# A change to a kernel

A Trainium2 kernel in raw Bass. Each change is traced through the code before it is run; then its result is given, and at the end why.

## The inputs

The reference program's inputs, by name, type and shape:

~~~text
x: float32 [2, 1024, 256]
cond_1024: float32 [2, 256]
L0_attn_Wq: float32 [256, 256]
L0_attn_Wk: float32 [256, 256]
L0_attn_Wv: float32 [256, 256]
L0_attn_conv_q: float32 [256, 4]
L0_attn_conv_k: float32 [256, 4]
L0_attn_conv_v: float32 [256, 4]
L0_attn_Wb: float32 [256, 4]
L0_attn_fir_s: float32 [256, 3]
L0_attn_fir_m: float32 [256, 15]
L0_attn_fir_l: float32 [256, 64]
L0_attn_gW1: float32 [5376, 512]
L0_attn_gb1: float32 [512]
L0_attn_gW2: float32 [512, 20]
L0_attn_gb2: float32 [20]
L0_attn_log_tau: float32 [4]
L0_attn_eps_logit: float32 [4, 5]
L0_attn_norm_w: float32 [64]
L0_attn_Wo: float32 [256, 256]
L0_cond2_W: float32 [256, 512]
L0_cond2_b: float32 [256]
L0_cond2_alpha: float32 [256]
L0_ffn_gate_w: float32 [8, 256]
L0_ffn_gate_b: float32 [8]
L0_ffn_w1: float32 [8, 1024, 256]
L0_ffn_b1: float32 [8, 1024]
L0_ffn_w2: float32 [8, 256, 1024]
L0_ffn_b2: float32 [8, 256]
~~~

## The kernel

This version passes the check below. Parts that the changes do not touch are left out, as marked.

~~~python
from collections import namedtuple
from contextlib import ExitStack
import numpy as np
import concourse.bass as bass
from concourse import mybir
F32 = mybir.dt.float32
ALU = mybir.AluOpType
ACT = mybir.ActivationFunctionType
AX = mybir.AxisListType
P = 128
B, T, D = 2, 1024, 256
C = D // P
J = C * B
H, DV = 4, 64
NP = 5
NS = 4
SUB = 4
DT = 0.001
PER_DT = float(np.float32(1) / np.float32(DT))
KQ = 4
FIR = (3, 15, 64)
FPAD = max(FIR)
CH = 64
CHUNKS = T // CH
# ... lines 25 to 30 stand in the diff
class Shared:
    pass
def load_and_spike(nc, d, m):
    PARTS = 2
    TU = T // PARTS
    SU = TU * SUB
    UNITS = PARTS * J
    RING = J
    HALF = float(1.5 * 2 ** 23)
    I16 = mybir.dt.int16
    with ExitStack() as own:
        sb = lambda n, s, t=F32: own.enter_context(nc.sbuf_tensor("spike_" + n, s, t))
        sem = lambda n: m.early.enter_context(nc.semaphore("spike_" + n))
        v0 = sb("v0", [P, J])
        v_start = sb("v_start", [P, J])
        rate1 = [sb(f"rate1_{i}", [P, TU]) for i in range(2)]
        rate4 = [sb(f"rate4_{i}", [P, TU]) for i in range(2)]
        rate = [sb(f"rate{i}", [P, SU]) for i in range(RING)]
        line = [sb(f"line{i}", [P, SUB, TU]) for i in range(2)]
        volt = [sb(f"volt{i}", [P, SU]) for i in range(RING)]
        count = [sb(f"count{i}", [P, 2 + SU], I16) for i in range(RING)]
        over = [sb(f"over{i}", [P, 2 + SU], I16) for i in range(RING)]
        spikes = [sb(f"spikes{i}", [P, SU], I16) for i in range(RING)]
        outside = sb("outside", [P, SU], mybir.dt.bfloat16)
        bad = sb("bad", [P, 2 * UNITS])
        low = sb("low", [P, 1])
        mid = sb("mid", [P, 1])
        mid_up = sb("mid_up", [P, 1])
        found = own.enter_context(nc.sbuf_tensor("found", [P, 2], F32))
        found_int = own.enter_context(nc.sbuf_tensor("found_int", [1, 1], mybir.dt.int32))
        exact_v = sb("exact", [P, 5, J])
        pick = sb("pick", [P, 2 * P])
        W_TILES = NS * NP * H * DV // P
        W_CHUNK = 5
        CHUNKS = W_TILES // W_CHUNK
        wbuf = sb("wbuf", [P, 2, W_CHUNK, HF])
        w_bank = own.enter_context(nc.psum_tensor("w_bank", [P, HF], F32))
        bad_sum = own.enter_context(nc.psum_tensor("bad_sum", [P, 2 * UNITS], F32))
        (x_in, edge_set, w_used, started, rated, rated4, spread, summed, lined, rounded,
         counted, scanned2, flagged, recounted, corrected, scanned3, checked, spiked, joined,
         exact) = map(sem, (
             "x_in", "edge_set", "w_used", "started", "rated", "rated4", "spread", "summed",
             "lined", "rounded", "counted", "scanned2", "flagged", "recounted", "corrected", "scanned3", "checked",
             "spiked", "joined", "exact"))
        w_in = [sem(f"gate_w_in{i}") for i in range(2)]
        m.done_with = [x_in, edge_set, w_used, started, rated, rated4, spread, summed, lined, rounded, counted, scanned2,
                       flagged, recounted, corrected, scanned3, checked, spiked, joined, exact, *w_in]
        w_stat = d.gW1[D:, :].rearrange("(k p) n -> p k n", p=P)
        x_of = lambda u: m.xT[:, u % J, u // J * TU:(u // J + 1) * TU]
        block = own.enter_context(nc.Block())
        @block.sync
        def _(sp):
            for c in range(C):
                sp.dma_start(m.xT[:, c * B:(c + 1) * B, :], d.xT[c * P:(c + 1) * P]).then_inc(x_in, 16)
                sp.dma_start(v0[:, c * B:(c + 1) * B], d.condT[c * P:(c + 1) * P]).then_inc(x_in, 16)
            sp.dma_start(pick[:], d.c_pick).then_inc(x_in, 16)
            for ch in range(CHUNKS):
                if ch >= 2:
                    sp.wait_ge(w_used, ch - 1)
                sp.dma_start(wbuf[:, ch % 2], w_stat[:, ch * W_CHUNK:(ch + 1) * W_CHUNK, :]).then_inc(w_in[ch % 2], 16)
        @block.gpsimd
        def _(pool):
            for i in range(RING):
                nc.gpsimd.memset(count[i][:, 0:2], 0.0).then_inc(edge_set, 1)
                nc.gpsimd.memset(over[i][:, 0:2], 0.0).then_inc(edge_set, 1)
            nc.gpsimd.memset(low[:], -(1.0 - 2.0 ** -24)).then_inc(edge_set, 1)
            nc.gpsimd.memset(mid[:], -0.5).then_inc(edge_set, 1)
            nc.gpsimd.memset(mid_up[:], -0.5 + 2.0 ** -24).then_inc(edge_set, 1)
            pool.wait_ge(edge_set, 2 * RING + 3)
        @block.scalar
        def _(act):
            act.wait_ge(edge_set, 2 * RING + 3)
            act.wait_ge(x_in, 5 * 16)
            def slope(u):
                if u >= 2:
                    act.wait_ge(summed, u - 1)
                nc.scalar.activation(rate4[u % 2][:], x_of(u), ACT.Relu, scale=float(SUB * DT)).then_inc(rated4, 1)
            def widen(u):
                i = u % RING
                act.wait_ge(rated, u + 1)
                if u >= RING:
                    act.wait_ge(scanned3, u - RING + 1)
                nc.scalar.copy(rate[i][:].rearrange("p (t s) -> p t s", s=SUB),
# ... lines 114 to 125 left out
            def emit(u):
                part, j = divmod(u, J)
                act.wait_ge(corrected, u + 1)
                nc.scalar.activation(m.hs[:, j, part * TU:(part + 1) * TU],
# ... lines 130 to 152 left out
            act.wait_ge(w_used, CHUNKS)
            nc.scalar.copy(m.w1s[:], w_bank[:]).then_inc(w_used, 1)
            act.wait_ge(w_used, CHUNKS + 1)
            act.wait_ge(spiked, UNITS)
        @block.tensor
        def _(pe):
            pe.wait_ge(x_in, 5 * 16)
            for ch in range(CHUNKS):
                pe.wait_ge(w_in[ch % 2], 16 * (ch // 2 + 1))
                for i in range(W_CHUNK):
                    pair, a = divmod(ch * W_CHUNK + i, NS // 2)
                    at = P - 64 * a - pair
                    last = nc.tensor.matmul(w_bank[:], pick[:, at:at + P], wbuf[:, ch % 2, i, :],
                                            start=(ch == 0 and i == 0), stop=(ch == CHUNKS - 1 and i == W_CHUNK - 1))
# ... lines 167 to 170 left out
        def _(dve):
# ... lines 172 to 236 left out
            with dve.If(wrong > 0):
                nc.vector.tensor_copy(v, v0[:]).then_inc(exact, 1)
                with dve.Fori(0, T) as t:
                    for k in range(SUB):
                        at = t * (6 * SUB + 1) + (6 * k + 1)
                        dve.wait_ge(exact, at)
                        nc.vector.scalar_tensor_tensor(u, m.xT[:, :, bass.ds(t, 1)].rearrange("p j o -> p (j o)"),
# ... lines 244 to 254 left out
                    nc.vector.tensor_scalar(m.hs[:, :, bass.ds(t, 1)].rearrange("p j o -> p (j o)"), s, PER_DT, None,
                                            ALU.mult).then_inc(exact, 1)
            dve.wait_ge(joined, 4)
def project(nc, d, m):
    with ExitStack() as own:
        sb = lambda n, s: own.enter_context(nc.sbuf_tensor("proj_" + n, s, F32))
# ... lines 261 to 285 left out
        TILES = T // P
# ... lines 287 to 299 left out
        def _(pe):
# ... lines 301 to 308 left out
            for u, (i, j) in enumerate(UNITS):
# ... lines 310 to 312 left out
                for n in range(HALVES):
                    for k in range(C):
                        last = nc.tensor.matmul(pj[u % 2][:, n * N:(n + 1) * N], w[:, i, k, c * P:(c + 1) * P],
                                                m.hs[:, k * B + b, n * N:(n + 1) * N],
# ... lines 317 to 325 left out
            for a in range(B * TILES):
                b, i = divmod(a, TILES)
                for k in range(C):
                    last = nc.tensor.matmul(ps[:, a * H:(a + 1) * H], m.hs[:, k * B + b, i * P:(i + 1) * P], wb4[:, k, :],
# ... lines 330 to 337 left out
        def _(act):
# ... lines 339 to 347 left out
            for u in range(len(UNITS)):
# ... lines 349 to 351 left out
                nc.scalar.copy(pre[:, u % 2, KQ - 1:], pj[u % 2][:]).then_inc(pre_ready, 1)
# ... lines 353 to 392 left out
def fir(nc, d, m):
    TILES = B * T // P
    WINDOWS = B * CHUNKS
# ... lines 396 to 401 left out
    with ExitStack() as own:
        sb = lambda n, s: own.enter_context(nc.sbuf_tensor("fir_" + n, s, F32))
# ... lines 404 to 408 left out
        v_bank, y_bank, z_bank, s_bank = (
            [own.enter_context(nc.psum_tensor(f"fir_{n}_bank{i}", [P, N], F32)) for i in range(2)] for n in "vyzs")
        (taps_in, cleared, v_psum, vt_ready, short_step, short_ready, y_psum, y_ready, z_psum, z_ready, s_psum,
         s_ready, v_path) = map(sem, (
             "taps_in", "cleared", "v_psum", "vt_ready", "short_step", "short_ready", "y_psum", "y_ready", "z_psum",
             "z_ready", "s_psum", "s_ready", "v_path"))
        band_in = [sem(f"band_in{i}") for i in range(RING)]
        short = m.xT
# ... lines 417 to 433 left out
        def _(pool):
# ... lines 435 to 438 left out
            for b in range(B):
                nc.gpsimd.tensor_copy(m.path[:, b * T // P:(b + 1) * T // P, NP - 1, :],
                                      vt[:, b * CHUNKS:(b + 1) * CHUNKS, :].rearrange(
# ... lines 442 to 444 left out
        def _(pe):
            for i in range(V_BANKS):
                if i >= 2:
                    pe.wait_ge(vt_ready, i - 1)
                for w in range(2 * i, 2 * i + 2):
                    b, t0 = w // CHUNKS, w % CHUNKS * CH
                    for c in range(C):
                        at = w % 2 * D + c * P
                        last = nc.tensor.transpose(v_bank[i % 2][:, at:at + P], m.v[:, c * B + b, t0:t0 + P], m.eye[:])
# ... lines 454 to 466 left out
            def turned(n):
                pe.wait_ge(y_ready, n + 1)
                if n >= 2:
                    pe.wait_ge(z_ready, 4 * (n - 1))
# ... lines 471 to 474 left out
            def short_turned(i):
# ... lines 476 to 478 left out
                for a in range(2 * i, 2 * i + 2):
                    b, t0 = divmod(a * P, T)
                    for c in range(C):
                        at = a % 2 * D + c * P
                        last = nc.tensor.transpose(s_bank[i % 2][:, at:at + P], short[:, c * B + b, t0:t0 + P], m.eye[:])
# ... lines 484 to 492 left out
        def _(act):
            for i in range(V_BANKS):
                act.wait_ge(v_psum, i + 1)
                nc.scalar.copy(vt[:, 2 * i:2 * i + 2, :].rearrange("p w v -> p (w v)"),
                               v_bank[i % 2][:]).then_inc(vt_ready, 1)
            def short_out(i):
                act.wait_ge(s_psum, i + 1)
                nc.scalar.copy(m.path[:, 2 * i:2 * i + 2, 0, :],
                               s_bank[i % 2][:].rearrange("p (a v) -> p a v", v=D)).then_inc(s_ready, 1)
            for n in range(STEPS):
# ... lines 503 to 505 left out
                nc.scalar.copy(y[n % 2][:], y_bank[n % 2][:]).then_inc(y_ready, 1)
# ... lines 507 to 510 left out
        def _(dve):
# ... lines 512 to 524 left out
            for n in range(STEPS):
                dve.wait_ge(z_psum, n + 1)
                for f in range(2):
                    for half in range(2):
                        to = m.path[half * CH:(half + 1) * CH, :, LONG_AT[f], n * STEP:(n + 1) * STEP]
                        z = z_bank[n % 2][f * CH:(f + 1) * CH].rearrange("p (r q i h) -> p i r q h", r=PER, q=G, h=2)
                        nc.vector.tensor_copy(to.rearrange("p i (r q) -> p i r q", q=G),
                                              z[:, :, :, :, half]).then_inc(z_ready, 1)
            dve.wait_ge(z_ready, 4 * STEPS)
def attend(nc, d, m):
    HALF = CHUNKS // 2
# ... lines 536 to 538 left out
    with ExitStack() as own:
        sb = lambda n, s: own.enter_context(nc.sbuf_tensor("delta_" + n, s, F32))
# ... lines 541 to 548 left out
        tt = m.xT[:].rearrange("p j t -> p (j t)").rearrange("p (x i) -> p x i", i=CH)
# ... lines 550 to 575 left out
        def _(pe):
# ... lines 577 to 663 left out
            for n in range(CHUNKS):
                if n:
                    rest_k(n)
                if n + 1 < CHUNKS:
                    turned_k(n + 1)
                change(n)
                if n + 1 < CHUNKS:
# ... lines 671 to 673 left out
                if n < CHUNKS - 1:
# ... lines 675 to 683 left out
        def _(act):
            def raw_out(h):
                for g in range(RAWS):
                    act.wait_ge(raw_psum, h * RAWS + g + 1)
                    nc.scalar.copy(raw[h][:, g * PER:(g + 1) * PER, :].rearrange("p x t -> p (x t)"),
# ... lines 689 to 697 left out
            def low_out(h):
                for g in range(MIDS):
                    act.wait_ge(low_psum, h * MIDS + g + 1)
                    for e in range(2):
                        at = h * CJ + g * CJ // MIDS
                        nc.scalar.copy(tt[blk(e, 0), at:at + CJ // MIDS, BLK:],
# ... lines 704 to 712 left out
            for n in range(CHUNKS):
                i, half = divmod(n, 2)
                act.wait_ge(r_psum, n + 1)
                nc.scalar.copy(rest[n % 2][:], r_bank).then_inc(rest_ready, 1)
                if n + 1 < CHUNKS:
                    kt_out(n + 1)
                act.wait_ge(u_psum, n + 1)
                nc.scalar.copy(us[n % 2][:], u_bank).then_inc(us_ready, 1)
                if n < CHUNKS - 1:
                    act.wait_ge(s_psum, n + 1)
                    nc.scalar.copy(state[(n + 1) % 2][:], s_bank).then_inc(state_ready, 1)
                act.wait_ge(o_psum, n + 1)
                for e in range(2):
                    to = m.path[hd(half), :, NP - 2, :].rearrange("p (b i) (c e v) -> p i e c b v", b=B, c=C, e=2)[:, i, e]
                    nc.scalar.mul(to, o_bank[hd(e)].rearrange("p (c b) v -> p c b v", b=B), -1.0).then_inc(o_ready, 1)
                if n == HALF - 3:
                    mid_out(1)
                if n == HALF - 2:
                    low_out(1)
            act.wait_ge(o_ready, 2 * CHUNKS)
        @block.vector
        def _(dve):
            dve.wait_ge(upto_in, 16)
            GROW = 2 * (BLK - 1)
            def fetch(h):
                dve.wait_ge(raw_ready, RAWS * (h + 1))
                if h:
                    dve.wait_ge(inv_scaled, 1)
                for e in range(2):
                    for x in range(2):
                        nc.vector.transpose(below[blk(e, x)].rearrange("p i q -> p i q"),
                                            raw[h][blk(e, x), :, x * BLK:(x + 1) * BLK].rearrange("p n i -> p i n")
                                            ).then_inc(moved, 1)
                nc.vector.transpose(beta[:], m.beta[:, h * HALF:(h + 1) * HALF, :].rearrange("p n j -> p (n j)")
                                    ).then_inc(moved, 1)
                if h:
                    dve.wait_ge(tt_ready, 4)
                    dve.wait_ge(top_ready, 2)
                nc.vector.memset(inv[:], 0.0).then_inc(set_, 1)
                dve.wait_ge(set_, 2 * h + 1)
                nc.vector.memset(inv[:].rearrange("p i c -> p (i c)")[:, ::BLK + 1], 1.0).then_inc(set_, 1)
                dve.wait_ge(moved, 5 * (h + 1))
                nc.vector.tensor_tensor(below[:], below[:], beta[:].unsqueeze(2).broadcast_to([P, BLK, BLK]),
                                        ALU.mult).then_inc(scaled, 1)
                dve.wait_ge(scaled, h + 1)
                dve.wait_ge(set_, 2 * h + 2)
            def grow(h, q):
                left, w = BLK - 1 - q, q + 1
                more = grown[:, 0:left * w].rearrange("p (i c) -> p i c", c=w)
                if q:
                    dve.wait_ge(inv_ready, h * (BLK - 1) + q)
                nc.vector.tensor_tensor(more, below[:, q + 1:, q].unsqueeze(2).broadcast_to([P, left, w]),
                                        inv[:, q, 0:w].unsqueeze(1).broadcast_to([P, left, w]), ALU.mult).then_inc(grown_ready, 1)
                dve.wait_ge(grown_ready, h * (BLK - 1) + q + 1)
                nc.vector.tensor_tensor(inv[:, q + 1:, 0:w], inv[:, q + 1:, 0:w], more, ALU.subtract).then_inc(inv_ready, 1)
            def send(h):
                dve.wait_ge(inv_ready, (h + 1) * (BLK - 1))
                nc.vector.tensor_tensor(inv[:], inv[:], beta[:].unsqueeze(1).broadcast_to([P, BLK, BLK]),
                                        ALU.mult).then_inc(inv_scaled, 1)
                dve.wait_ge(inv_scaled, h + 1)
                if h:
                    dve.wait_ge(mid_psum, MIDS)
                for e in range(2):
                    nc.vector.transpose(top[blk(e, 0)].rearrange("p n c -> p c n"),
                                        inv[blk(e, 0)].rearrange("p r c -> p c r")).then_inc(top_ready, 1)
                for e in range(2):
                    for x in range(2):
                        nc.vector.transpose(tt[blk(e, x), h * CJ:(h + 1) * CJ, x * BLK:(x + 1) * BLK].rearrange("p n r -> p r n"),
                                            inv[blk(e, x)]).then_inc(tt_ready, 1)
            def local(n):
                dve.wait_ge(l_psum, n + 1)
                nc.vector.tensor_tensor(loc[n % 2][:], l_bank, upto[:].unsqueeze(1).broadcast_to([P, J, CH]),
                                        ALU.mult).then_inc(loc_ready, 1)
            fetch(0)
            for q in range(BLK - 1):
                grow(0, q)
            send(0)
            local(0)
            fetch(1)
            SLICE = 8
            for n in range(1, CHUNKS):
                if n <= 4:
                    for q in range((n - 1) * SLICE, min(n * SLICE, BLK - 1)):
                        grow(1, q)
                if n == 4:
                    send(1)
                local(n)
# ... lines 800 to 815 stand in the diff
        nw = sb("nw", [P, 1])
        b2 = sb("gb2r", [P, PH])
        raw = sb("raw", [P, 2, PH])
        itau = sb("itau", [P, PH])
        eps = sb("eps", [P, PH])
        keep = sb("keep", [P, PH])
        tmp = sb("tmp", [P, 4, PH])
        lg = sb("lg", [P, TILES, H, NP])
        top = sb("top", [P, TILES * H])
        pr = [sb(f"pr{i}", [P, TILES, H, NP]) for i in range(2)]
        o = sb("o", [P, TILES, D])
# ... lines 827 to 833 stand in the diff
        names = ("g_in", "w1s_scaled", "gb1_in", "st_set", "small", "soft_exp", "x_in", "sq_ready",
                 "plain_sums", "sq_sums", "norm_ready", "st_psum", "st_ready", "hid_psum", "gelu_ready", "lg_psum",
                 "soft", "shifted", "exp_ready", "probs_ready", "weighted", "mixed", "squared", "ms_ready", "root_ready", "rs_ready",
# ... lines 837 to 843 stand in the diff
        def _(sp):
            sp.dma_start(w1h[:], d.gW1[0:D, :].rearrange("(c p) n -> p c n", p=P)).then_inc(s.g_in, 16)
            sp.dma_start(w2[:], d.gW2.rearrange("(f p) n -> p f n", p=P)).then_inc(s.g_in, 16)
            sp.dma_start(wo[:], d.Wo.rearrange("(c p) n -> p c n", p=P)).then_inc(s.g_in, 16)
            for h in range(P // DV):
                sp.dma_start(nw[h * DV:(h + 1) * DV, :], d.norm_w.unsqueeze(1)).then_inc(s.g_in, 16)
            sp.dma_start(b2[:], d.gb2.partition_broadcast(P)).then_inc(s.g_in, 16)
            sp.dma_start(raw[:, 0, 0:H], d.log_tau.partition_broadcast(P)).then_inc(s.g_in, 16)
            sp.dma_start(raw[:, 1, :], d.eps_logit.rearrange("h p -> (h p)").partition_broadcast(P)).then_inc(s.g_in, 16)
            for c in range(C):
                sp.dma_start(m.xT[:, c * B:(c + 1) * B, :], d.xT[c * P:(c + 1) * P]).then_inc(s.x_in, 16)
            sp.wait_ge(s.w1s_scaled, 1)
            sp.dma_start(m.w1s[31:32, :], d.gb1.unsqueeze(0)).then_inc(s.gb1_in, 16)
        @block.gpsimd
        def _(pool):
            for i in range(2):
                nc.gpsimd.memset(st[i][:], 0.0).then_inc(s.st_set, 1)
            pool.wait_ge(s.st_set, 2)
            for i in range(2):
                nc.gpsimd.memset(st[i][:, :, 31:32], 1.0).then_inc(s.st_set, 1)
            def weigh(a):
                n, k = divmod(a, TILES)
                x = path(a).rearrange("q p (h v) -> q p h v", v=DV)
                w = pr[n % 2][:, k].rearrange("q h p -> q p h").unsqueeze(3).broadcast_to([P, NP, H, DV])
                pool.wait_ge(s.probs_ready, n + 1)
                nc.gpsimd.tensor_tensor(x, x, w, ALU.mult).then_inc(s.weighted, 1)
            for a in range(CHUNKS * TILES):
                weigh(a)
        @block.scalar
        def _(act):
            act.wait_ge(s.small, 2)
            nc.scalar.activation(tmp[:, 1, 0:H], tmp[:, 0, 0:H], ACT.Exp, scale=-1.0).then_inc(s.soft_exp, 1)
            act.wait_ge(s.soft_exp, 1)
            nc.scalar.activation(tmp[:, 2, 0:H], tmp[:, 1, 0:H], ACT.Ln, bias=m.ones[:, 0:1]).then_inc(s.soft_exp, 1)
            act.wait_ge(s.g_in, LOADS * 16)
            nc.scalar.activation(tmp[:, 3, :], raw[:, 1, :], ACT.Sigmoid).then_inc(s.soft_exp, 1)
            def turn(a):
                if a >= 2:
                    act.wait_ge(s.sq_sums, a - 1)
# ... lines 883 to 892 stand in the diff
            def norm(n):
                act.wait_ge(s.sq_sums, TILES * (n + 1))
                nc.scalar.activation(st[n % 2][:, :, 96:96 + PH], st[n % 2][:, :, 32:32 + PH], ACT.Sqrt,
                                     bias=m.tiny[:]).then_inc(s.norm_ready, 1)
            def root(n):
                act.wait_ge(s.ms_ready, n + 1)
                nc.scalar.activation(rs[:], ms[:], ACT.Sqrt, bias=m.eps5[:], scale=1.0 / DV).then_inc(s.root_ready, 1)
            def turned_back(a):
                act.wait_ge(s.ot_psum, a + 1)
                k = a % TILES
                nc.scalar.copy(o_t[:, :, k * P:(k + 1) * P],
                               hid_bank[k % 2][:, 0:D].rearrange("p (c t) -> p c t", c=C)).then_inc(s.ot_ready, 1)
            for i in range(CHUNKS + 1):
                for k in range(TILES):
                    if i < CHUNKS:
                        turn(i * TILES + k)
                    if i and k == 1:
                        gelu(i - 1)
                    if i and k == 3:
                        expo(i - 1)
                if i:
                    root(i - 1)
                if i < CHUNKS:
                    norm(i)
                if i:
                    for k in range(TILES):
                        turned_back((i - 1) * TILES + k)
        @block.tensor
        def _(pe):
            def hidden(n):
                b, t0 = where(n)
                pe.wait_ge(s.norm_ready, n + 1)
                pe.wait_ge(s.plain_sums, TILES * (n + 1))
                for k in range(TILES):
                    last = nc.tensor.transpose(st_bank[:, k * P:(k + 1) * P], st[n % 2][:, k, :], m.eye[:])
                last.then_inc(s.st_psum, 1)
                for f in range(HF // P):
# ... lines 930 to 939 stand in the diff
                for k in range(TILES):
                    for f in range(HF // P):
                        last = nc.tensor.matmul(st_bank[:, k * PH:(k + 1) * PH], gel[:, f, k * P:(k + 1) * P], w2[:, f, :],
                                                start=(f == 0), stop=(f == HF // P - 1))
                last.then_inc(s.lg_psum, 1)
            def turn_back(a):
                k = a % TILES
                pe.wait_ge(s.on_ready, a // TILES + 1)
                if a >= 2:
                    pe.wait_ge(s.ot_ready, a - 1)
                for c in range(C):
                    last = nc.tensor.transpose(hid_bank[k % 2][:, c * P:(c + 1) * P], o[:, k, c * P:(c + 1) * P],
                                               m.eye[:])
                last.then_inc(s.ot_psum, 1)
            def out_proj(n):
                pe.wait_ge(s.ot_ready, TILES * (n + 1))
                for c in range(C):
# ... lines 957 to 963 stand in the diff
            pe.wait_ge(s.st_set, 4)
            pe.wait_ge(s.gb1_in, 16)
            pe.wait_ge(s.w1s_scaled, 2)
            for i in range(CHUNKS + 1):
                if i:
                    hidden(i - 1)
                    logits(i - 1)
                    for k in range(TILES):
                        turn_back((i - 1) * TILES + k)
                    out_proj(i - 1)
        @block.vector
        def _(dve):
            dve.wait_ge(s.g_in, LOADS * 16)
            nc.vector.tensor_scalar(m.w1s[0:96, :], m.w1s[0:96, :], 1.0 / DV, None, ALU.mult).then_inc(s.w1s_scaled, 1)
            nc.vector.tensor_scalar(wo[:].rearrange("p c n -> p (c n)"), wo[:].rearrange("p c n -> p (c n)"),
                                    nw[:], None, ALU.mult).then_inc(s.w1s_scaled, 1)
            nc.vector.tensor_scalar(tmp[:, 1, 0:H], raw[:, 0, 0:H], -1.0, None, ALU.mult).then_inc(s.small, 1)
            dve.wait_ge(s.small, 1)
            nc.vector.tensor_tensor(tmp[:, 0, 0:H], tmp[:, 1, 0:H], raw[:, 0, 0:H], ALU.max).then_inc(s.small, 1)
            dve.wait_ge(s.soft_exp, 2)
            nc.vector.scalar_tensor_tensor(raw[:, 0, 0:H], raw[:, 0, 0:H], 0.0, tmp[:, 2, 0:H], ALU.max,
                                           ALU.add).then_inc(s.small, 1)
            dve.wait_ge(s.small, 3)
            nc.vector.tensor_scalar(raw[:, 0, 0:H], raw[:, 0, 0:H], 0.5, None, ALU.add).then_inc(s.small, 1)
            dve.wait_ge(s.small, 4)
            nc.vector.reciprocal(tmp[:, 0, 0:H], raw[:, 0, 0:H]).then_inc(s.small, 1)
            dve.wait_ge(s.small, 5)
            by_head = lambda x: x.rearrange("p (h q) -> p h q", q=NP)
            nc.vector.tensor_copy(by_head(itau[:]), tmp[:, 0, 0:H].unsqueeze(2).broadcast_to([P, H, NP])).then_inc(s.small, 1)
            dve.wait_ge(s.soft_exp, 3)
            nc.vector.tensor_scalar(eps[:], tmp[:, 3, :], 0.2, None, ALU.mult).then_inc(s.small, 1)
            dve.wait_ge(s.small, 7)
            nc.vector.tensor_reduce(tmp[:, 1, 0:H], by_head(eps[:]), AX.X, ALU.add).then_inc(s.small, 1)
            dve.wait_ge(s.small, 8)
            nc.vector.tensor_scalar(tmp[:, 2, 0:H], tmp[:, 1, 0:H], -1.0, 1.0, ALU.mult, ALU.add).then_inc(s.small, 1)
            dve.wait_ge(s.small, 9)
            nc.vector.tensor_copy(by_head(keep[:]), tmp[:, 2, 0:H].unsqueeze(2).broadcast_to([P, H, NP])).then_inc(s.small, 1)
            dve.wait_ge(s.small, 10)
            dve.wait_ge(s.st_set, 4)
            dve.wait_ge(s.x_in, C * 16)
            def sums(a):
                n, k = divmod(a, TILES)
                x = path(a).rearrange("q p (h v) -> q (p h) v", v=DV)
                nc.vector.tensor_reduce(st[n % 2][:, k, 0:PH], x, AX.X, ALU.add)
                nc.vector.tensor_reduce(st[n % 2][:, k, 64:64 + PH], x, AX.X, ALU.add,
                                        apply_absolute_value=True).then_inc(s.plain_sums, 1)
                dve.wait_ge(s.sq_ready, a + 1)
                nc.vector.tensor_reduce(st[n % 2][:, k, 32:32 + PH],
                                        sq[:, a % 2].rearrange("q p (h v) -> q (p h) v", v=DV), AX.X,
                                        ALU.add).then_inc(s.sq_sums, 1)
            SOFT = 6
            def scores(n):
                rows = lambda x: x[:].rearrange("q t h p -> q t (h p)")
                each = lambda x: x[:].unsqueeze(1).broadcast_to([P, TILES, PH])
                flat = lg[:].rearrange("q t h p -> q (t h) p")
                dve.wait_ge(s.lg_psum, n + 1)
                nc.vector.tensor_tensor(rows(lg), st_bank[:, 0:TILES * PH].rearrange("p (t n) -> p t n", t=TILES),
                                        each(b2), ALU.add).then_inc(s.soft, 1)
                dve.wait_ge(s.soft, SOFT * n + 1)
                nc.vector.tensor_tensor(rows(lg), rows(lg), each(itau), ALU.mult).then_inc(s.soft, 1)
                dve.wait_ge(s.soft, SOFT * n + 2)
                nc.vector.tensor_reduce(top[:], flat, AX.X, ALU.max).then_inc(s.soft, 1)
                dve.wait_ge(s.soft, SOFT * n + 3)
                nc.vector.tensor_tensor(flat, flat, top[:].unsqueeze(2).broadcast_to([P, TILES * H, NP]),
                                        ALU.subtract).then_inc(s.shifted, 1)
            def probs(n):
                rows = lambda x: x[:].rearrange("q t h p -> q t (h p)")
                each = lambda x: x[:].unsqueeze(1).broadcast_to([P, TILES, PH])
                flat = lambda x: x[:].rearrange("q t h p -> q (t h) p")
                dve.wait_ge(s.exp_ready, n + 1)
                nc.vector.tensor_reduce(top[:], flat(lg), AX.X, ALU.add).then_inc(s.soft, 1)
                dve.wait_ge(s.soft, SOFT * n + 4)
                nc.vector.reciprocal(top[:], top[:]).then_inc(s.soft, 1)
                dve.wait_ge(s.soft, SOFT * n + 5)
                nc.vector.tensor_tensor(flat(lg), flat(lg), top[:].unsqueeze(2).broadcast_to([P, TILES * H, NP]),
                                        ALU.mult).then_inc(s.soft, 1)
                dve.wait_ge(s.soft, SOFT * n + 6)
                nc.vector.tensor_tensor(rows(lg), rows(lg), each(keep), ALU.mult).then_inc(s.shifted, 1)
                dve.wait_ge(s.shifted, 2 * n + 2)
                nc.vector.tensor_tensor(rows(pr[n % 2]), rows(lg), each(eps), ALU.add).then_inc(s.probs_ready, 1)
            def combine(a):
                n, k = divmod(a, TILES)
                dve.wait_ge(s.weighted, a + 1)
                if n:
                    dve.wait_ge(s.ot_psum, TILES * n)
                nc.vector.tensor_reduce(o[:, k, :], path(a).rearrange("q p c -> q c p"), AX.X,
                                        ALU.add).then_inc(s.mixed, 1)
            def squares(n):
                dve.wait_ge(s.mixed, TILES * (n + 1))
                nc.vector.tensor_tensor(o2[:], o[:], o[:], ALU.mult).then_inc(s.squared, 1)
                dve.wait_ge(s.squared, n + 1)
                nc.vector.tensor_reduce(ms[:], o2[:].rearrange("q t (h v) -> q (t h) v", v=DV), AX.X,
                                        ALU.add).then_inc(s.ms_ready, 1)
            def normed(n):
                dve.wait_ge(s.root_ready, n + 1)
                nc.vector.reciprocal(rs[:], rs[:]).then_inc(s.rs_ready, 1)
                dve.wait_ge(s.rs_ready, n + 1)
                x = o[:].rearrange("q t (h v) -> q (t h) v", v=DV)
                nc.vector.tensor_tensor(x, x, rs[:].unsqueeze(2).broadcast_to([P, TILES * H, DV]),
                                        ALU.mult).then_inc(s.on_ready, 1)
# ... lines 1064 to 1072 stand in the diff
                        sums(i * TILES + k)
                    if i and k == 2:
                        scores(i - 1)
                    if i and k == 3:
                        probs(i - 1)
                if i:
                    for k in range(TILES):
                        combine((i - 1) * TILES + k)
                    squares(i - 1)
                    normed(i - 1)
                    residual(i - 1)
            dve.wait_ge(s.z_ready, C * CHUNKS)
def recur(nc, d, m):
    SWEEPS, TOL = 8, 4e-6
    HALVES = T // N
    UNITS = B * HALVES * C
    ALL = SWEEPS * UNITS
    with ExitStack() as own:
        sb = lambda n, s: own.enter_context(nc.sbuf_tensor("recur_" + n, s, F32))
        sem = lambda n: m.whole.enter_context(nc.semaphore("recur_" + n))
        wg = sb("wg", [P, 2 * C, D])
        bias = sb("bias_g", [P, C])
        alpha = sb("alpha", [P, C])
        leak = sb("leak", [P, C])
        leak_neg = sb("leak_neg", [P, C])
        leak_j = sb("leak_j", [P, J])
        zw = sb("zw", [P, J, T])
        other = sb("h_other", [P, J, 1 + T])
        step = sb("step", [P, UNITS, N])
        rest = sb("rest", [P, UNITS, N])
        change = sb("change", [P, UNITS, N])
        worst = sb("worst", [P, UNITS])
        fine = sb("fine", [P, UNITS])
        found = sb("found5", [P, 2])
        one = sb("one_step", [P, 3, J])
        start = sb("h_start", [P, C, B])
        found_int = own.enter_context(nc.sbuf_tensor("found5_int", [1, 1], mybir.dt.int32))
        bank = [own.enter_context(nc.psum_tensor(f"r_bank{i}", [P, N], F32)) for i in range(8)]
        names = ("w_in", "ahead", "turned", "turned_out", "rows_out", "leaks", "zw_psum", "zw_ready", "h_ready", "a_psum", "g_ready", "gz_ready",
                 "u_ready", "f_ready", "sq_ready", "j_ready", "res_ready", "change_ready", "worst_ready",
                 "fine_ready", "fine_psum", "verdict", "seq_h", "seq_psum", "seq_a", "seq_g", "seq_u", "seq_hl")
        s = namedtuple("RecurSemaphores", names)(*(sem(n) for n in names))
        state = (m.h, other)
        RING = 4
        a_bank = bank[:RING]
        j_bank = bank[RING:]
        LAG_F, LAG_R, LAG_SCAN, LAG_ADD = 1, 1, 2, 3
        def unit(u):
            bn, c = divmod(u % UNITS, C)
            b, n = divmod(bn, HALVES)
            return b, n * N, c
        def before(u):
            b, t0, c = unit(u)
            return state[u // UNITS % 2][:, c * B + b, t0:t0 + N]
        def at(u):
            b, t0, c = unit(u)
            return state[u // UNITS % 2][:, c * B + b, 1 + t0:1 + t0 + N]
        def after(u):
            b, t0, c = unit(u)
            return state[(u // UNITS + 1) % 2][:, c * B + b, 1 + t0:1 + t0 + N]
        block = own.enter_context(nc.Block())
        @block.sync
        def _(sp):
            sp.dma_start(wg[:], d.wgT.rearrange("(k p) n -> p k n", p=P)).then_inc(s.w_in, 16)
            sp.dma_start(bias[:], d.bg).then_inc(s.w_in, 16)
            sp.dma_start(alpha[:], d.alpha).then_inc(s.w_in, 16)
            sp.dma_start(start[:], d.condT.rearrange("(c p) b -> p c b", p=P)).then_inc(s.w_in, 16)
            for i in range(UNITS):
                sp.wait_ge(s.turned_out, i + 1)
                sp.dma_start(m.z_rows[2 * i * P:2 * (i + 1) * P, :].rearrange("(a p) n -> p a n", p=P),
                             change[:, i, :].rearrange("p (a n) -> p a n", n=D)).then_inc(s.rows_out, 16)
            for e in range(E):
                sp.dma_start(m.w1[:, e], d.w1T[e].rearrange("(c p) n -> p c n", p=P)).then_inc(s.ahead, 16)
            sp.wait_ge(s.ahead, 16 * E)
        W_IN = 16 * 4
        @block.tensor
        def _(pe):
            for i in range(UNITS):
                for a in range(2 * i, 2 * i + 2):
                    b, t0 = divmod(a * P, T)
                    for c in range(C):
                        at_c = a % 2 * D + c * P
                        last = nc.tensor.transpose(bank[i][:, at_c:at_c + P], m.xT[:, c * B + b, t0:t0 + P], m.eye[:])
                last.then_inc(s.turned, 1)
            pe.wait_ge(s.w_in, W_IN)
            for u in range(UNITS):
                b, t0, c = unit(u)
                pe.wait_ge(s.turned_out, u + 1)
                for k in range(C):
                    last = nc.tensor.matmul(bank[u][:], wg[:, C + k, c * P:(c + 1) * P], m.xT[:, k * B + b, t0:t0 + N],
# ... lines 1163 to 1166 left out
            for u in range(ALL):
                b, t0, c = unit(u)
# ... lines 1169 to 1171 left out
                nc.tensor.matmul(out, m.eye[:], zw[:, c * B + b, t0:t0 + N], start=True, stop=False)
                pe.wait_ge(s.h_ready, u - u % C + C)
                for k in range(C):
                    last = nc.tensor.matmul(out, wg[:, k, c * P:(c + 1) * P],
                                            state[u // UNITS % 2][:, k * B + b, t0:t0 + N], start=False,
# ... lines 1177 to 1193 left out
        def _(act):
            act.wait_ge(s.w_in, W_IN)
            for u in range(UNITS):
                b, t0, c = unit(u)
                j = c * B + b
                nc.scalar.activation(m.h[:, j, 1 + t0:1 + t0 + N], m.xT[:, j, t0:t0 + N], ACT.Tanh,
                                     scale=0.5).then_inc(s.h_ready, 1)
            for u in range(UNITS):
                b, t0, c = unit(u)
                act.wait_ge(s.zw_psum, u + 1)
                nc.scalar.activation(zw[:, c * B + b, t0:t0 + N], bank[u][:], ACT.Identity,
# ... lines 1205 to 1255 left out
        def _(dve):
# ... lines 1257 to 1270 left out
            def argument(u):
                b, t0, c = unit(u)
                x = a_bank[u % RING][:]
                dve.wait_ge(s.g_ready, u + 1)
                nc.vector.tensor_tensor(x, x, m.xT[:, c * B + b, t0:t0 + N], ALU.mult).then_inc(s.gz_ready, 1)
                dve.wait_ge(s.gz_ready, u + 1)
                nc.vector.scalar_tensor_tensor(x, before(u), leak[:, c:c + 1], x, ALU.mult, ALU.add).then_inc(s.u_ready, 1)
            def solve(u):
                b, t0, c = unit(u)
                r = u % UNITS
                first = 0.0 if t0 == 0 else change[:, r - C, N - 1:N]
                dve.wait_ge(s.j_ready, u + 1)
                dve.wait_ge(s.res_ready, u + 1)
                if t0:
# ... lines 1285 to 1307 left out
            with dve.If(apart > 0):
                nc.vector.tensor_copy(one[:, 0, :], m.h[:, :, 0]).then_inc(s.seq_h, 1)
                at_t = lambda x, t: x[:, :, bass.ds(t, 1)].rearrange("p j o -> p (j o)")
                with dve.Fori(0, T) as t:
# ... lines 1312 to 1316 left out
                    nc.vector.tensor_tensor(one[:, 1, :], one[:, 1, :], at_t(m.xT, t), ALU.mult).then_inc(s.seq_u, 1)
# ... lines 1318 to 1321 left out
def experts(nc, d, m, out):
    TOK = B * T
    TILES = TOK // P
    K2 = EH // P
    with ExitStack() as own:
        sb = lambda n, s: own.enter_context(nc.sbuf_tensor("moe_" + n, s, F32))
# ... lines 1328 to 1335 left out
        before = sb("before", [P, P])
# ... lines 1337 to 1369 left out
        hid_bank = [own.enter_context(nc.psum_tensor(f"x_hid{i}", [P, N], F32)) for i in range(2)]
# ... lines 1371 to 1383 left out
        def tokens(x, a, c):
            b, t0 = divmod(a * P, T)
            off = x.shape[2] - T
            return x[:, c * B + b, off + t0:off + t0 + P]
# ... lines 1388 to 1434 left out
        def _(pe):
# ... lines 1436 to 1451 left out
            nc.tensor.matmul(hid_bank[0][:, 0:TILES * E], before[:], flat, start=True, stop=True)
            nc.tensor.matmul(hid_bank[1][:, 0:TILES * E], m.ones[:], flat, start=True, stop=True).then_inc(s.count_psum, 1)
# ... lines 1454 to 1470 left out
            def hidden(g, e):
                pe.wait_ge(s.xt_ready, g + 1)
                for n in range(EH // N):
                    if g:
                        pe.wait_ge(s.hid_ready, 2 * (g - 1) + n + 1)
                    for c in range(C):
                        last = nc.tensor.matmul(hid_bank[n][:], xt[:, c, :], m.w1[:, bass.ds(e, 1), c, n * N:(n + 1) * N].rearrange("p o n -> p (o n)"),
# ... lines 1478 to 1509 left out
        def _(act):
            for a in range(TILES):
# ... lines 1512 to 1514 left out
                nc.scalar.copy(row[:, a % RING, :], tr_bank[a % 2][:, 0:D]).then_inc(s.row_ready, 1)
# ... lines 1516 to 1527 left out
        def _(dve):
# ... lines 1529 to 1546 left out
            nc.vector.tensor_copy(total[:], hid_bank[1][:, 0:TILES * E].rearrange("p (a e) -> p a e", e=E)).then_inc(s.r, 1)
# ... lines 1548 to 1566 left out
            nc.vector.tensor_tensor(place[:], place[:], hid_bank[0][:, 0:TILES * E].rearrange("p (a e) -> p a e", e=E),
# ... lines 1568 to 1610 left out
            def hid_out(g):
                for n in range(2):
# ... lines 1613 to 1615 left out
                    nc.vector.tensor_copy(hid[:, n * N:(n + 1) * N], hid_bank[n][:]).then_inc(s.hid_ready, 1)
# ... lines 1617 to 1654 left out
def bands(taps):
# ... lines 1656 to 1658 left out
    return np.where(inside, taps[:, np.clip(at, 0, k - 1)], np.float32(0)).transpose(1, 0, 2)
def layer_kernel(nc, ins, out):
    d = namedtuple("Inputs", ins)(**ins)
    with ExitStack() as ctx:
        def sb(name, shape, life=ctx):
            return life.enter_context(nc.sbuf_tensor(name, shape, F32))
# ... lines 1665 to 1672 left out
        m.xT = sb("xT", [P, J, T])
        consts_in = ctx.enter_context(nc.semaphore("consts_in"))
        with ExitStack() as attn:
            m.w1s = sb("w1s", [P, HF], attn)
            m.hs = sb("hs", [P, J, T], attn)
# ... lines 1678 to 1691 left out
            with ExitStack() as delta:
                m.q = sb("q", [P, J, T], delta)
                m.k = sb("k", [P, J, T], delta)
                m.beta = sb("beta", [P, CHUNKS, J], delta)
# ... lines 1696 to 1708 left out
def kernel(**inputs):
# ... lines 1710 to 1717 left out
    lay["xT"] = a["x"].transpose(2, 0, 1)
# ... lines 1719 to 1738 left out
~~~

## The check

Each version is built for the chip and then run in the instruction-level simulator with its race detector on. The run must end, and the outputs must be finite and agree with the reference within bounds. A version can fail by a data race, a semaphore race, a deadlock, NaN or inf, wrong values, a read of memory that it has not written, or a refusal by the build. The simulator fills memory that was never written with NaN and refuses most reads of bytes that still belong to an earlier tile.

## Change 1, to the kernel above

~~~diff
--- before.py
+++ after.py
@@ -25,6 +25,7 @@
 HF = 512
 E, EH = 8, 1024
 N = 512
+NM = 256
 SEG = 128
 BLOCKS = B * T // P + E - 1
 BAND_M = CH - FIR[1] + 1
@@ -800,16 +801,16 @@
             dve.wait_ge(loc_ready, CHUNKS)
             dve.wait_ge(tt_ready, 8)
 def mix(nc, d, m):
-    TILES = N // P
-    CHUNKS = B * T // N
+    TILES = NM // P
+    CHUNKS = B * T // NM
     PH = NP * H
     with ExitStack() as own:
         sb = lambda n, s: own.enter_context(nc.sbuf_tensor("mix_" + n, s, F32))
         sem = lambda n: m.whole.enter_context(nc.semaphore("mix_" + n))
         sq = sb("path_sq", [P, 2, NP, D])
         st = [sb(f"st{i}", [P, TILES, P]) for i in range(2)]
-        st_t = sb("st_t", [P, N])
-        gel = sb("gel", [P, HF // P, N])
+        st_t = sb("st_t", [P, NM])
+        gel = sb("gel", [P, HF // P, NM])
         w1h = sb("w1h", [P, C, HF])
         w2 = sb("gw2", [P, HF // P, PH])
         wo = sb("wo", [P, C, D])
@@ -827,7 +828,7 @@
         o2 = sb("o2", [P, TILES, D])
         ms = sb("ms", [P, TILES * H])
         rs = sb("rs", [P, TILES * H])
-        o_t = sb("o_t", [P, C, N])
+        o_t = sb("o_t", [P, C, NM])
         st_bank = own.enter_context(nc.psum_tensor("st_bank", [P, N], F32))
         hid_bank = [own.enter_context(nc.psum_tensor(f"hid_bank{i}", [P, N], F32)) for i in range(2)]
         wo_bank = [own.enter_context(nc.psum_tensor(f"wo_bank{i}", [P, N], F32)) for i in range(C)]
@@ -837,7 +838,7 @@
                  "on_ready", "ot_psum", "ot_ready", "wo_psum", "z_ready")
         s = namedtuple("MixSemaphores", names)(*(sem("m_" + n) for n in names))
         path = lambda a: m.path[:, a]
-        where = lambda n: (n // (T // N), (n % (T // N)) * N)
+        where = lambda n: (n // (T // NM), (n % (T // NM)) * NM)
         block = own.enter_context(nc.Block())
         LOADS = 8
         @block.sync
@@ -883,10 +884,10 @@
                 nc.scalar.activation(sq[:, a % 2], path(a), ACT.Square).then_inc(s.sq_ready, 1)
             def gelu(n):
                 act.wait_ge(s.st_psum, n + 1)
-                nc.scalar.copy(st_t[:], st_bank[:]).then_inc(s.st_ready, 1)
+                nc.scalar.copy(st_t[:], st_bank[:, 0:NM]).then_inc(s.st_ready, 1)
                 for f in range(HF // P):
                     act.wait_ge(s.hid_psum, 4 * n + f + 1)
-                    nc.scalar.activation(gel[:, f, :], hid_bank[f % 2][:], ACT.Gelu).then_inc(s.gelu_ready, 1)
+                    nc.scalar.activation(gel[:, f, :], hid_bank[f % 2][:, 0:NM], ACT.Gelu).then_inc(s.gelu_ready, 1)
             def expo(n):
                 act.wait_ge(s.shifted, 2 * n + 1)
                 nc.scalar.activation(lg[:], lg[:], ACT.Exp).then_inc(s.exp_ready, 1)
@@ -930,10 +931,10 @@
                     if n or f >= 2:
                         pe.wait_ge(s.gelu_ready, 4 * n + f - 1)
                     for c in range(C):
-                        nc.tensor.matmul(hid_bank[f % 2][:], w1h[:, c, f * P:(f + 1) * P],
-                                         m.hs[:, c * B + b, t0:t0 + N], start=(c == 0), stop=False)
+                        nc.tensor.matmul(hid_bank[f % 2][:, 0:NM], w1h[:, c, f * P:(f + 1) * P],
+                                         m.hs[:, c * B + b, t0:t0 + NM], start=(c == 0), stop=False)
                     pe.wait_ge(s.st_ready, n + 1)
-                    nc.tensor.matmul(hid_bank[f % 2][:], m.w1s[:, f * P:(f + 1) * P], st_t[:],
+                    nc.tensor.matmul(hid_bank[f % 2][:, 0:NM], m.w1s[:, f * P:(f + 1) * P], st_t[:],
                                      start=False, stop=True).then_inc(s.hid_psum, 1)
             def logits(n):
                 pe.wait_ge(s.gelu_ready, 4 * n + 4)
@@ -957,7 +958,7 @@
                     if n:
                         pe.wait_ge(s.z_ready, C * (n - 1) + c + 1)
                     for k in range(C):
-                        last = nc.tensor.matmul(wo_bank[c][:], wo[:, k, c * P:(c + 1) * P], o_t[:, k, :],
+                        last = nc.tensor.matmul(wo_bank[c][:, 0:NM], wo[:, k, c * P:(c + 1) * P], o_t[:, k, :],
                                                 start=(k == 0), stop=(k == C - 1))
                     last.then_inc(s.wo_psum, 1)
             pe.wait_ge(s.g_in, LOADS * 16)
@@ -1064,9 +1065,9 @@
             def residual(n):
                 b, t0 = where(n)
                 for c in range(C):
-                    x = m.xT[:, c * B + b, t0:t0 + N]
+                    x = m.xT[:, c * B + b, t0:t0 + NM]
                     dve.wait_ge(s.wo_psum, C * n + c + 1)
-                    nc.vector.tensor_tensor(x, x, wo_bank[c][:], ALU.add).then_inc(s.z_ready, 1)
+                    nc.vector.tensor_tensor(x, x, wo_bank[c][:, 0:NM], ALU.add).then_inc(s.z_ready, 1)
             for i in range(CHUNKS + 1):
                 for k in range(TILES):
                     if i < CHUNKS:
~~~

### Trace

1. The hunks in diff order.
- Constants: adds `NM = 256`.
- Head of `mix`: `TILES` goes from N // P = 4 to NM // P = 2, and `CHUNKS` from 4 to 2048 // 256 = 8. `st_t` becomes [P, 256] and `gel` [P, 4, 256]. Buffers shaped by `TILES` halve without an edit (`st`, `lg`, `top`, `pr`, `o`, `o2`, `ms`, `rs`).
- `o_t` becomes [P, 2, 256]. PSUM tensors keep [P, 512].
- `where`: strides of NM, so four chunks per batch.
- `gelu`: reads `st_bank[:, 0:NM]` and `hid_bank[f % 2][:, 0:NM]`.
- `hidden`: writes 256 columns of `hid_bank`, and reads 256 columns of `m.hs` and `st_t`.
- `out_proj`: writes `wo_bank[c][:, 0:NM]`.
- `residual`: adds 256 columns into `m.xT`.
- The three driver loops of the scalar, tensor and vector queues carry no edits.

2. Shapes of the edited operands. `st_t` [P, 256] takes `st_bank[:, 0:256]`. Hidden's transposes fill that range with k = 0, 1 at columns 0:128 and 128:256, so no unwritten column is read. `gel[:, f, :]` is 256 wide, matching its source. `o_t[:, k, :]` is 256 wide, matching `wo_bank[c][:, 0:NM]`. In logits, k * PH + PH reaches 40 columns, and scores reads `st_bank[:, 0:TILES * PH]` = 0:40. All match, and each matmul stays within one 2 KiB bank.

3. Indices of `where`. n = 0 gives (0, 0), n = 3 gives (0, 768), n = 4 gives (1, 0) and n = 7 gives (1, 768). The last slice ends at 1024 = T. `path(a)` runs a = 0..15, since CHUNKS * TILES is still 16. In bounds.

4. Space. Every changed SBUF buffer shrinks or stays, and PSUM allocations are unchanged. A refusal for space has no source here.

5. Literal trip numbers in the loops. The scalar loop reads `for k in range(TILES):` with `if i and k == 1: gelu(i - 1)` and `if i and k == 3: expo(i - 1)`. `range(2)` gives k = 0, 1. Thus gelu is emitted for i = 1..8, but is expo emitted at all? No value of k equals 3, so no `Exp` over `lg` exists and `s.exp_ready` has no increment.

6. The vector loop has `if i and k == 2: scores(i - 1)` and `if i and k == 3: probs(i - 1)` under the same `for k in range(TILES)`. The hunk at the loop's head shows `for k in range(TILES):` as unchanged context, and the printed body follows it. With k in {0, 1}, neither function is emitted. Missing increments are therefore `s.soft`, `s.shifted` and `s.probs_ready`; the only increment of `s.probs_ready` printed is the last instruction of `probs`.

7. Who waits for those? On the Pool queue, `weigh(0)` executes `pool.wait_ge(s.probs_ready, n + 1)`, which is ≥ 1. The value stays 0, so `s.weighted` is never incremented. Could a hidden line raise `probs_ready`? The whole bodies of the Pool, scalar and tensor blocks are printed or in the diff, and none touches it.

8. Vector queue by hand.
- i = 0: sums(0) and sums(1) give `plain_sums` = 2 and `sq_sums` = 2, fed by turn(0) and turn(1), which bring `sq_ready` to 2.
- i = 1: sums(2) and sums(3) write `st[1]`; turn(2) passes on `sq_sums` ≥ 1 and turn(3) on ≥ 2. Then combine(0) executes `dve.wait_ge(s.weighted, a + 1)`, which is ≥ 1, and stops for ever.

9. Scalar queue.
- i = 0: norm(0) waits `sq_sums` ≥ 2, which is met, and `norm_ready` = 1.
- i = 1: turn(2), then turn(3), then gelu(0), which waits for `st_psum` ≥ 1 and `hid_psum` 1..4. It ends with `gelu_ready` = 4. Then root(0) waits for `ms_ready` ≥ 1, which squares(0) would supply behind the stuck combine. It stops.

10. Tensor queue. hidden(0) passes `norm_ready` ≥ 1 and `plain_sums` ≥ 2. For f = 0, 1 no `gelu_ready` wait is made; f = 2 waits for ≥ 1 and f = 3 for ≥ 2, supplied by gelu(0). logits(0) waits for `gelu_ready` ≥ 4, met. turn_back(0) waits for `on_ready` ≥ 1, which normed(0) alone supplies. It stops too. All four compute queues are blocked.

11. Does something else trip before that point? `st_bank`: the transposes increment `st_psum` and the scalar copy waits for it. logits overwrites the bank only after `gelu_ready` ≥ 4, and the gelu instructions follow the `st_t` copy. ScalarE's queue is FIFO, and the third matmul also waits `st_ready` ≥ 1, which proves that the copy completed. `hid_bank[0]` is reused at f = 2 only after `gelu_ready` ≥ 1, and `hid_bank[1]` at f = 3 after ≥ 2. That closes the bank collisions.

12. `sq[:, a % 2]`: turn(2) overwrites slot 0 after `sq_sums` ≥ 1, so sums(0) has read it; turn(3) overwrites slot 1 after ≥ 2. `st[1]` is disjoint from `st[0]`, which hidden(0) reads. `path` in chunk 0 is only read, because weigh never starts. No new race or unwritten read appears among the instructions that do execute; the `lg` and `pr` readers are either not emitted or blocked.

13. Weighing. The resizing is consistent in shapes, but the hard-coded trip numbers 2 and 3 are out of reach of two trips. The softmax stages vanish while their consumers remain. The stop is certain on every schedule and comes at the first chunk, before any output could be compared. The forecast is a deadlock: Pool waiting on `probs_ready` ≥ 1, with the vector, scalar and tensor queues waiting behind it.

Verdict before the run: it deadlocks (chance of passing: 2 in 100).

### Result

The version deadlocked.

~~~text
DeadlockException: Deadlock detected!
simulate(): machine quiescent with 65 timeline(s) still parked — deadlock:
  core 0 I-3908: parked on SemWait { wait: SyncWait { sync_type: semaphore, id: 201, ant_name: Some("mix_m_probs_ready"), wait_mode: sem_ge_imm, wait_value: Some(1), wait_reg: None }, receive_overhead_ns: 35 }
  core 0 I-3966: parked on SemWait { wait: SyncWait { sync_type: semaphore, id: 205, ant_name: Some("mix_m_ms_ready"), wait_mode: sem_ge_imm, wait_value: Some(1), wait_reg: None }, receive_overhead_ns: 8 }
[cut]
~~~

## Trying a fix

Steps 5 to 7 found this. The message's `mix_m_probs_ready`, wait value 1, is `weigh(0)`; `mix_m_ms_ready`, value 1, is `root(0)`. Its remaining entries are cut. A repair must emit `scores`, `expo` and `probs` once per chunk, at the last of two trips.

~~~diff
--- before.py
+++ after.py
@@ -910,5 +910,5 @@
                     if i and k == 1:
                         gelu(i - 1)
-                    if i and k == 3:
+                    if i and k == TILES - 1:
                         expo(i - 1)
                 if i:
@@ -1073,7 +1073,6 @@
                     if i < CHUNKS:
                         sums(i * TILES + k)
-                    if i and k == 2:
+                    if i and k == TILES - 1:
                         scores(i - 1)
-                    if i and k == 3:
                         probs(i - 1)
                 if i:
~~~

Each chunk now runs both `turn` calls, `gelu` and `expo` on the scalar queue, and both `sums` calls, `scores` and `probs` on the vector queue, so the chain to `weigh`, `combine`, `root` and `turn_back` is supplied. The new risk is reuse over eight chunks: `st_bank` is protected by `on_ready`, `st[n % 2]` by `lg_psum`, and `pr[n % 2]` by `weighted`. The counts match, so a pass is likely. Chance of passing: 93 in 100.

The patched version passed the check.

The run confirms that the stages once per chunk end the deadlock and leave the outputs within bounds; the patched version was not run on a chip. The patch cures the fault and keeps `NM = 256`. Both `sums` calls of a chunk remain, but none now stands between `scores` and `probs`. The text before the patch says that a repair must emit all three stages at the last trip, which is stricter than the code asks. By the code `scores` could stand at `k == 0`, ahead of the second `sums`: the `gelu` that it depends on follows `turn(2 * i + 1)`, which waits only for `sq_sums` ≥ 2 * i, met by the `sums` calls of earlier chunks. No run tested either hunk alone.

## Why change 1 failed

The rule comes from the code: a wait whose increment is never emitted cannot be met. Before the change `TILES` was 4, so k reached 2 and 3 and each of the three stages was emitted once per chunk. A chip would hang too, since the Trainium skill's "Debugging Trainium Hangs" lists unsatisfiable semaphore waits as a usual cause; not run there.

The trace in hindsight. The forecast was right. Steps 5 and 6 decided it, and steps 7 and 9 name the two waits that the message prints. The stops of the vector queue on `weighted` (step 8) and of the tensor queue on `on_ready` (step 10) follow from the code, but the part of the message shown does not name them. The patched version, which alters only where the loops call `scores`, `expo` and `probs`, bears out the resized shapes and indices of steps 2 and 3 under the simulator. Steps 11 and 12 looked only at instructions that run before the stop; their limits hold for that case.

To carry over. When a change shrinks a loop's trip count, check every literal index compared with the loop variable: a stage hung on an index that is no longer reached is not emitted, and a wait that needs its increments can never be met unless other instructions supply the count.
